# A change to a kernel

A Trainium2 kernel in Tile. Each change is traced through the code before it is run; then its result is given, and at the end why.

## The inputs

The reference program's inputs, by name, type and shape:

~~~text
L0_attn_x: float32 [4, 512, 128]
L0_attn_wq: float32 [128, 128]
L0_attn_wk: float32 [128, 128]
L0_attn_wv: float32 [128, 128]
L0_attn_wgq: float32 [128, 64]
L0_attn_wgk: float32 [128, 64]
L0_attn_wgv: float32 [128, 64]
L0_attn_r_out_w: float32 [64, 128]
L0_attn_gate_local_w: float32 [16, 8]
L0_attn_gate_remote_w: float32 [16, 8]
L0_attn_w_out: float32 [128, 128]
L0_ffn_w_gate: float32 [352, 128]
L0_ffn_w_up: float32 [352, 128]
L0_ffn_w_down: float32 [128, 352]
L1_attn_w_q: float32 [128, 1024]
L1_attn_w_k: float32 [128, 1024]
L1_attn_w_v: float32 [128, 1024]
L1_attn_w_u: float32 [1024, 128]
L1_attn_b_u: float32 [128]
L1_ffn_w1_w: float32 [512, 128]
L1_ffn_w1_s: float32 [512]
L1_ffn_w2_w: float32 [512, 128]
L1_ffn_w2_s: float32 [512]
L1_ffn_h1_w: float32 [512, 512]
L1_ffn_h1_s: float32 [512]
L1_ffn_h2_w: float32 [512, 512]
L1_ffn_h2_s: float32 [512]
L1_ffn_w3_w: float32 [128, 512]
L1_ffn_w3_s: float32 [128]
L2_attn_Wqkv: float32 [128, 384]
L2_attn_Wproj: float32 [128, 128]
L2_attn_lambda_q1: float32 [64]
L2_attn_lambda_k1: float32 [64]
L2_attn_lambda_q2: float32 [64]
L2_attn_lambda_k2: float32 [64]
L2_ffn_Wqkv: float32 [6, 128, 3072]
L2_ffn_q_scale: float32 [6, 64]
L2_ffn_k_scale: float32 [6, 64]
L2_ffn_Wo: float32 [6, 1024, 128]
L2_ffn_ln_g: float32 [6, 128]
L2_ffn_ln_b: float32 [6, 128]
L2_ffn_W1: float32 [6, 128, 682]
L2_ffn_b1: float32 [6, 682]
L2_ffn_W2: float32 [6, 341, 128]
L2_ffn_b2: float32 [6, 128]
L3_attn_A: float32 [128, 16, 16]
L3_attn_Bp: float32 [128, 16]
L3_attn_Cp: float32 [128, 16]
L3_attn_Dp: float32 [128]
L3_attn_Wg: float32 [128, 128]
L3_attn_bg: float32 [128]
L3_attn_gamma: float32 [128]
L3_attn_beta: float32 [128]
L3_ffn_wqkv: float32 [2, 128, 1536]
L3_ffn_q_scale: float32 [2, 64]
L3_ffn_k_scale: float32 [2, 64]
L3_ffn_wo: float32 [2, 512, 128]
L3_ffn_ln_g: float32 [2, 128]
L3_ffn_ln_b: float32 [2, 128]
L3_ffn_w1: float32 [2, 128, 682]
L3_ffn_b1: float32 [2, 682]
L3_ffn_w2: float32 [2, 341, 128]
L3_ffn_b2: float32 [2, 128]
~~~

## The kernel

This version passes the check below. Parts that the changes do not touch are left out, as marked.

~~~python
import math
from contextlib import ExitStack
import numpy as np
import concourse.bass as bass
import concourse.tile as tile
from concourse import mybir
F32 = mybir.dt.float32
BF16 = mybir.dt.bfloat16
AF = mybir.ActivationFunctionType
ALU = mybir.AluOpType
AX = mybir.AxisListType
PSUM = bass.MemoryType.PSUM
DRAM = bass.MemoryType.DRAM
B, S, D = 4, 512, 128
NTOK = B * S
NT = S // 128
# ... lines 17 to 20 left out
HID = 341
HID_TILES = ((0, 128), (128, 128), (256, 85))
L2F = dict(depth=6, heads=16, window=32)
L3F = dict(depth=2, heads=8, window=64)
NCOLS = 13
class Net:
    def __init__(self, tc, ctx, a, out):
        self.tc, self.nc, self.a, self.out = tc, tc.nc, a, out
        self.ctx, nc = ctx, self.nc
        self.pool = lambda name, bufs=1, **kw: tc.tile_pool(name=name, bufs=bufs, **kw)
# ... lines 31 to 36 left out
        self.mean = core[:, 128:256]
        self.flip = core[:, 256:384]
        self.row = core[0:4, 384:896].rearrange("k (q p) -> k q p", q=4)
        self.eps = self.keep.tile([128, 1], F32, name="eps")
        nc.vector.memset(self.eps, 1e-5)
        self.xn = self.keep.tile([128, NTOK], F32, name="xn")
        self.turn = 0
    def stream(self, src, s=None):
        stack = ExitStack()
        pool = stack.enter_context(self.pool("stream"))
        self.xT = pool.tile([128, NTOK], F32, name="xT")
        self.sT = pool.tile([128, NTOK], F32, name="sT")
        for b in range(B):
            self.nc.sync.dma_start(self.tok(self.xT, b), self.tok(src, b))
            if s is not None:
                self.nc.scalar.dma_start(self.tok(self.sT, b), self.tok(s, b))
        return stack
    def scratch(self):
        stack = ExitStack()
# ... lines 56 to 64 stand in the diff
        return hb
    @staticmethod
    def tok(t, b):
        return t[:, b * S : (b + 1) * S]
    def load(self, pool, src, shape=None, name=None, tag="", queue=None):
        t = pool.tile(list(shape or src.shape), F32, name=name, tag=tag or name)
        (queue or self.nc.sync).dma_start(t, src)
        return t
    def copy(self, out, in_):
        self.turn ^= 1
        if self.turn:
            self.nc.vector.tensor_copy(out, in_)
        else:
            self.nc.scalar.copy(out, in_)
    def S2(self):
        return self.psS.tile([128, 2, 512], F32, name="S", tag="S")
    def T(self):
        return self.psT.tile([128, 4, 128], F32, name="T", tag="T")
    def M(self):
        return self.psM.tile([128, 512], F32, name="M", tag="M")
    def mm(self, out, lhsT, rhs, start=True, stop=True):
        self.nc.tensor.matmul(out, lhsT, rhs, start=start, stop=stop)
# ... lines 87 to 89 left out
    def layernorm(self, dst, src, gamma=None, beta=None):
        nc = self.nc
        m = self.M()
        self.mm(m, self.mean, src)
        xc = self.tmp.tile([128, S], F32, name="ln_xc", tag="ln_xc")
        nc.vector.tensor_tensor(xc, src, m, ALU.subtract)
        sq = self.tmp.tile([128, S], F32, name="sq", tag="sq")
        nc.scalar.activation(sq, xc, AF.Square)
        v = self.T().rearrange("p a b -> p (a b)")
        for q in range(NT):
            self.mm(v[:, q : q + 1], sq[:, q * 128 : (q + 1) * 128], self.mean[:, 0:1])
        sd = self.small.tile([128, NT], F32, name="ln_sd", tag="ln_sd")
        nc.scalar.activation(sd, v[:, 0:NT], AF.Sqrt, bias=self.eps)
        rstd = self.small.tile([128, NT], F32, name="ln_r", tag="ln_r")
        nc.vector.reciprocal(rstd, sd)
        t = self.T()
        self.transpose(t[0:NT, 0, :], rstd)
        rows = self.small.tile([NT, 128], F32, name="ln_rows", tag="ln_rows")
        nc.vector.tensor_copy(rows, t[0:NT, 0, :])
        bc = self.M()
        for q in range(NT):
            self.mm(bc[:, q * 128 : (q + 1) * 128], self.row[:, q, :], rows)
        if gamma is None:
            nc.vector.tensor_tensor(dst, xc, bc, ALU.mult)
        else:
            nc.vector.scalar_tensor_tensor(xc, xc, gamma, bc, ALU.mult, ALU.mult)
            nc.gpsimd.tensor_scalar(dst, xc, beta, None, ALU.add)
    def norm_x(self):
        for b in range(B):
            self.layernorm(self.tok(self.xn, b), self.tok(self.xT, b))
    def combine(self, b, f, scale=1.0, last=False):
        nc = self.nc
        g = self.tmp.tile([128, S], F32, name="gate", tag="rot")
        nc.scalar.activation(g, f, AF.Silu, scale=scale)
# ... lines 124 to 135 left out
    def local_latent_attention(self):
        nc, a, tok = self.nc, self.a, self.tok
        scale = 1.0 / math.sqrt(8.0)
        with self.pool("l0c") as C, self.pool("l0w", 2) as W:
# ... lines 140 to 149 left out
            k0 = self.load(C, a["k_l0"], name="k_l0", queue=nc.scalar)
# ... lines 151 to 164 left out
            for b in range(B):
# ... lines 166 to 178 left out
                V = W.tile([128, NT, 128], F32, name="l0_V")
# ... lines 180 to 218 left out
                for q in range(NT):
# ... lines 220 to 226 left out
                    P = W.tile([128, 16, 160], F32, name="l0_P")
# ... lines 228 to 252 left out
                    for g in range(4):
                        PT = W.tile([128, 5, 128], F32, name="l0_PT")
# ... lines 255 to 290 left out
                    PT = W.tile([128, 4, 128], F32, name="l0_PLT")
# ... lines 292 to 402 left out
    def causal_attention(self):
        nc, a, tok = self.nc, self.a, self.tok
        scale = 1.0 / 64.0
        tiles = (((0, 3, 0),), ((1, 3, 0),), ((0, 2, 0), (0, 0, 384)), ((1, 2, 0), (1, 0, 384)), ((0, 1, 0), (1, 1, 256)))
        with self.pool("l1c") as C, self.pool("l1w", 2) as W, self.pool("l1p", 4) as PP, \
                self.pool("l1ps", 3, space=PSUM) as PS, self.pool("l1po", 2, space=PSUM) as PO:
            S2 = lambda: PS.tile([128, 2, 512], F32, name="S", tag="S")
# ... lines 410 to 415 left out
            def values(b):
                V = W.tile([128, NT, 1024], F32, name="l1_V")
                for t in range(NT):
                    p = S2()
                    for n in range(2):
                        self.mm(
                            p[:, n, :], tok(self.xn, b)[:, t * 128 : (t + 1) * 128], w[:, 2048 + 512 * n : 2560 + 512 * n]
                        )
                    self.copy(V[:, t, :], p.rearrange("p a b -> p (a b)"))
                return V
# ... lines 426 to 434 left out
            def softmax(QK, tile_):
# ... lines 436 to 441 left out
                P = PP.tile([128, 2, S], F32, name="l1_P")
# ... lines 443 to 471 left out
            def turn(P, PT, tile_):
                t = S2()
                tv = t.rearrange("p e (i q) -> p e i q", q=128)
                for i in range(4):
                    for e in range(2):
                        self.transpose(tv[:, e, i, :], P[:, e, 128 * i : 128 * i + 128])
                for u, q, c in tile_:
                    self.copy(PT[u][:, :, 0 : q + 1, 128 * q : 128 * q + 128], tv[:, :, c // 128 : c // 128 + q + 1, :])
            def weigh(PT, V, OT, hp):
                o = PO.tile([128, S], F32, name="o", tag="o")
                for k in range(NT):
                    for e in range(2):
                        h = 2 * hp + e
                        nc.tensor.matmul(
                            o[64 * e : 64 * e + 64, 128 * k :], V[:, k, 64 * h : 64 * h + 64], PT[:, e, k, 128 * k :],
                            start=k == 0, stop=True, skip_group_check=k > 0,
                        )
                self.copy(OT[:, hp, :], o)
            def finish(b, OT):
# ... lines 491 to 494 left out
            units = [(b, g, i) for b in range(B) for g in range(4) for i in range(5)]
            rows, quads, made = {}, {}, {}
# ... lines 497 to 501 left out
            for i in range(len(units) + 2):
# ... lines 503 to 507 left out
                if i >= 2:
                    b, g, t = units[i - 2]
                    if t == 0:
                        PT = [PP.tile([128, 2, NT, S], F32, name="l1_PT", bufs=3) for _ in range(2)]
                    turn(made.pop(i - 2), PT, tiles[t])
                    if t == 4:
                        for u in range(2):
                            weigh(PT[u], *rows[b], 2 * g + u)
                        if g == 3:
                            finish(b, rows[b][1])
    def ternary_ffn(self):
        nc, a = self.nc, self.a
        with self.pool("f1c") as C, self.pool("f1w", 2) as W:
            w1 = self.load(C, a["l1_w1T"], name="f1_w1")
            w2 = self.load(C, a["l1_w2T"], name="f1_w2")
# ... lines 523 to 526 left out
            for b in range(B):
                xb = self.tok(self.xn, b)
                h = W.tile([128, 4, S], F32, name="f1_ha")
                for t in range(4):
                    p = self.S2()
                    self.mm(p[:, 0, :], w1[:, t * 128 : (t + 1) * 128], xb)
                    self.mm(p[:, 1, :], w2[:, t * 128 : (t + 1) * 128], xb)
                    z = W.tile([128, S], F32, name="f1_z")
                    nc.scalar.activation(z, p[:, 0, :], AF.Silu, scale=sc[:, t : t + 1])
                    nc.vector.scalar_tensor_tensor(h[:, t, :], p[:, 1, :], sc[:, 4 + t : 5 + t], z, ALU.mult, ALU.mult)
                for i, w in enumerate((h1, h2)):
                    g = W.tile([128, 4, S], F32, name=f"f1_h{i}")
                    for t in range(4):
                        p = self.M()
# ... lines 541 to 543 left out
                        nc.scalar.activation(g[:, t, :], p, AF.Gelu, scale=sc[:, c : c + 1])
                    h = g
                p = self.M()
                for k in range(4):
                    self.mm(p, w3[:, k, :], h[:, k, :], k == 0, k == 3)
                self.combine(b, p, scale=sc[:, 16:17])
    def diff_attention(self):
        with ExitStack() as stack:
            pool = lambda name, bufs=1, **kw: stack.enter_context(self.pool(name, bufs, **kw))
            d = _DiffAttention(
                self, pool("l2c"), pool("l2w", 2), pool("l2p", 3), pool("l2ps", 3, space=PSUM), pool("l2po", 2, space=PSUM),
                pool("l2d", 2, space=DRAM),
            )
            for i in range(5):
                run = []
                if i < 4:
                    run.append((d.maxima(i), 28))
                if i:
                    run.append((d.outputs(i - 1), 28))
                merge(run)
            d.project()
# ... lines 565 to 581 stand in the diff
            cols = self.load(C, a["l3_cols"], name="l3_cols")
            blk = self.load(C, a["k_blk8"], name="l3_blk", queue=nc.scalar)
            wg = self.load(C, a["l3_WgT"], name="l3_wg")
            hpad = DR.tile([128, 640], F32, name="l3_hpad")
            with self.pool("l3h") as H, self.pool("l3a", 2) as A:
                p1 = A.tile([128, 16, 128], F32, name="l3_pow")
                nc.gpsimd.memset(p1, 0.0)
                av = a["L3_attn_A"].rearrange("(g e) n m -> e n g m", e=8)
# ... lines 590 to 593 left out
                p1T = A.tile([128, 16, 128], F32, name="l3_powT")
                for g in range(0, 16, 4):
# ... lines 596 to 598 left out
                    self.copy(p1T[:, g : g + 4, :], t)
# ... lines 600 to 602 left out
                while True:
                    per = min(16, 512 // m)
                    for g0 in range(0, 16, per):
                        p = self.M()
                        for j in range(per):
                            self.mm(p[:, j * m : (j + 1) * m], p1[:, g0 + j, :], W[:, g0 + j, 0:m])
                        self.copy(W[:, g0 : g0 + per, m : 2 * m], p[:, 0 : per * m].rearrange("p (g u) -> p g u", u=m))
# ... lines 610 to 612 left out
                    p2 = A.tile([128, 16, 128], F32, name="l3_pow")
                    p2T = A.tile([128, 16, 128], F32, name="l3_powT") if 2 * m < S else None
                    for g0 in range(0, 16, 4):
                        for dst, l, r in ((p2, p1T, p1), (p2T, p1, p1T)):
                            if dst is None:
                                continue
# ... lines 619 to 621 left out
                            self.copy(dst[:, g0 : g0 + 4, :], t)
# ... lines 623 to 625 left out
                nc.vector.tensor_tensor(
                    cm[:, :, 0:8], blk.unsqueeze(1).to_broadcast([128, 16, 8]),
                    bc[:, 1, :].unsqueeze(2).to_broadcast([128, 16, 8]), ALU.mult,
                )
                cm = cm.rearrange("p g c -> p (g c)")
                p = self.M()
# ... lines 632 to 636 left out
                nc.vector.tensor_scalar(h[:, 127:128], p[:, 0:1], cols[:, 0:1], 1.0, ALU.add, ALU.add)
                nc.sync.dma_start(hpad, h)
            with self.pool("l3w", 2) as W, self.pool("l3t", 3) as TP:
# ... lines 640 to 657 left out
                ys = C.tile([128, 16, 128], F32, name="l3_ys")
# ... lines 659 to 681 left out
    def run(self):
        with self.stream(self.a["xT"]):
            with self.scratch():
                self.norm_x()
                self.local_latent_attention()
                self.fp4_swiglu()
                self.norm_x()
            self.causal_attention()
            with self.scratch():
                self.ternary_ffn()
                self.norm_x()
            self.diff_attention()
            dram = self.ctx.enter_context(self.pool("dram", space=DRAM))
            away = [dram.tile([128, NTOK], F32, name=n) for n in ("away_x", "away_s")]
            for t, d in zip((self.xT, self.sT), away):
                self.nc.sync.dma_start(d, t)
        self.transformer("l2", consts="k_l2", **L2F)
        with self.stream(*away):
            with self.scratch():
                for b in range(B):
                    self.combine(b, self.tok(self.xn, b))
                self.norm_x()
                self.recurrence()
            self.transformer("l3", consts="k_l3", **L3F)
            with self.scratch():
                for b in range(B):
                    self.combine(b, self.tok(self.xn, b), last=True)
def merge(run):
    run, totals = [g for g, _ in run], [t for _, t in run]
    done = [0.0] * len(run)
    while run:
        i = min(range(len(run)), key=lambda k: done[k])
        try:
            done[i] += next(run[i]) / totals[i]
        except StopIteration:
            del run[i], done[i], totals[i]
class _DiffAttention:
    BANKS = (((0, 0, 0),), ((1, 0, 0),), ((0, 1, 0), (0, 3, 384)), ((1, 1, 0), (1, 3, 384)), ((0, 2, 0), (1, 2, 256)))
    def __init__(self, net, C, W, PP, PS, PO, DR):
        self.net, self.nc, self.W, self.PP, self.PS, self.PO, self.DR = net, net.nc, W, PP, PS, PO, DR
# ... lines 722 to 749 left out
        self.made = {}
    def S2(self):
        return self.PS.tile([128, 2, 512], F32, name="S", tag="S")
    def mask(self, out):
        self.nc.tensor.matmul(out, self.identb, self.later, start=False, stop=True, skip_group_check=True)
    def maxima(self, quarter):
        net, nc, W = self.net, self.nc, self.W
# ... lines 757 to 780 left out
        V = W.tile([128, 8, 128], F32, name="l2_V")
# ... lines 782 to 823 left out
        self.made[quarter] = QT, KT, V
        yield 1
    def outputs(self, quarter):
        net, nc = self.net, self.nc
        QT, KT, V = self.made.pop(quarter)
        scale = 1.0 / math.sqrt(8.0)
        def values(m, bank, P):
            for e, i, c in bank:
                n = 128 * (4 - i)
                for b in range(B):
                    x = 32 * (2 * (b % 2) + e)
                    nc.tensor.matmul(
                        o[b // 2][x : x + 32, S - n : S], V[:, 4 * (m // 2) + i, 32 * b : 32 * b + 32],
                        P[b // 2][:, b % 2, c : c + n], start=i == 0, stop=True, skip_group_check=i > 0,
                    )
        for m in range(4):
            g = m // 2
            o = [self.PO.tile([128, S], F32, name="o", tag="o") for _ in range(2)]
            ready = None
            for bank in self.BANKS:
# ... lines 844 to 852 left out
                P = []
                for u in range(2):
                    P.append(self.PP.tile([128, 2, S], F32, name="l2_P", bufs=6))
                    nc.scalar.activation(P[u], s[u], AF.Exp, scale=scale)
                    for _, _, c in bank:
                        d = P[u][:, :, c : c + 128]
# ... lines 859 to 861 left out
                yield 1
                if ready:
                    values(m, *ready)
                ready = bank, P
            values(m, *ready)
            yield 1
            t = self.S2()
            for u in range(2):
                os = self.W.tile([128, S], F32, name="l2_os")
                net.copy(os, o[u])
                for q in range(NT):
                    net.transpose(t[:, u, 128 * q : 128 * q + 128], os[:, 128 * q : 128 * q + 128])
            tv = t.rearrange("p u (x d) -> p (u x) d", d=32)
            r = self.W.tile([128, 32], F32, name="l2_r")
            nc.vector.reciprocal(r, tv[:, :, 8])
            second = r.rearrange("p (x e) -> p x e", e=2)[:, :, 1]
            nc.vector.tensor_scalar(second, second, self.neg_lam, None, ALU.mult)
            pr = self.W.tile([128, 32, 8], F32, name="l2_pr")
            nc.vector.tensor_tensor(pr, tv[:, :, 0:8], r.unsqueeze(2).to_broadcast([128, 32, 8]), ALU.mult)
            pv = pr.rearrange("p (u q b e) d -> p u q b e d", u=2, q=NT, b=2)
            f = 32 * quarter + 8 * m
            for u in range(2):
                nc.gpsimd.tensor_tensor(
                    self.att[:, 2 * u : 2 * u + 2, :, f : f + 8].rearrange("p b q d -> p q b d"),
                    pv[:, u, :, :, 0, :], pv[:, u, :, :, 1, :], ALU.add,
                )
            yield 1
    def project(self):
        net, nc = self.net, self.nc
        sT = net.sT.rearrange("p (b c q) -> p b c q", b=B, q=NT)
        for b in range(B):
            t = self.S2()
# ... lines 894 to 900 left out
            nc.vector.tensor_copy(y, t[:, 1, :])
            p = self.PO.tile([128, S], F32, name="o", tag="o")
            net.mm(p, self.wp, y)
            net.copy(sT[:, b].rearrange("p c q -> p q c"), p.rearrange("p (q c) -> p q c", q=NT))
class _Transformer:
    def __init__(self, net, pre, heads, window, pools, consts):
        self.net, self.nc, self.a, self.pre = net, net.nc, net.a, pre
        self.heads, self.W, self.inner = heads, window, heads * 64
# ... lines 909 to 915 stand in the diff
        self.cols = net.load(C, a[pre + "cols"], name=pre + "_cols")
        k = net.load(C, a[consts][:, 0:288], name=pre + "_k", queue=nc.scalar)
        self.sel, self.spread, self.cen = k[:, 0:32], k[:, 32:160], k[:, 160:288]
        n = NT // self.T
        self.mask = C.tile([128, n, 512], BF16, name=pre + "_mask")
        nc.gpsimd.dma_start(self.mask, a[consts][:, 288 : 288 + 512 * n].rearrange("p (t n) -> p t n", t=n))
        self.identb = C.tile([128, 128], BF16, name=pre + "_identb")
        nc.vector.tensor_copy(self.identb, net.ident)
        self.ve = [C.tile([128, self.NU, 1024 // self.NB], F32, name=f"{pre}_ve{i}") for i in range(2)]
        for i in range(2 if self.split else 1):
# ... lines 926 to 932 stand in the diff
    def first(self):
# ... lines 934 to 939 stand in the diff
        return self.cols[:, l * NCOLS + i : l * NCOLS + i + 1]
    def part(self, kind, l, gp):
        key = kind, l, gp
        if key not in self.weights:
            nc, a, pre = self.nc, self.a, self.pre
            if kind == "qk":
                t = self.WT.tile([128, 1024], F32, name=pre + "_wqk", bufs=2)
                nc.sync.dma_start(t, a[pre + "Wqkv"][l][:, 1024 * gp : 1024 * (gp + 1)])
            elif kind == "v":
                t = self.WT.tile([128, 512], F32, name=pre + "_wv", bufs=2)
                c = 2 * self.inner + 512 * gp
                nc.sync.dma_start(t, a[pre + "Wqkv"][l][:, c : c + 512])
            else:
                t = self.WT.tile([128, 4, 128], F32, name=pre + "_wo", bufs=2)
                nc.sync.dma_start(t, a[pre + "Wo"][l][512 * gp : 512 * (gp + 1)].rearrange("(t p) n -> p t n", p=128))
            self.weights[key] = t
        return self.weights[key]
    def tables(self, l, i):
        if ("tab", l, i) not in self.weights:
            nc, pre = self.nc, self.pre
            tab = self.TB.tile([128, 2, 2, S], F32, name=pre + "_tab")
            nc.scalar.dma_start(tab, self.a["k_rot_" + pre][:, 4 * i : 4 * i + 4, :].rearrange("p (m h) s -> p m h s", m=2))
            for h in range(2):
                v = tab[:, :, h, :]
                nc.vector.tensor_scalar(v, v, self.col(l, 9 + 2 * i + h), None, ALU.mult)
            self.weights["tab", l, i] = tab
        return self.weights["tab", l, i]
    def ff_weights(self, l):
        if ("ff", l) not in self.weights:
            nc, a, pre, WT = self.nc, self.a, self.pre, self.WT
            w1 = WT.tile([128, 2 * HID], F32, name=pre + "_w1", bufs=1)
            nc.sync.dma_start(w1, a[pre + "W1"][l])
            w2 = WT.tile([128, 3, 128], F32, name=pre + "_w2", bufs=1)
            for j, (k0, rows) in enumerate(HID_TILES):
                nc.sync.dma_start(w2[0:rows, j, :], a[pre + "W2"][l, k0 : k0 + rows])
            self.weights["ff", l] = w1, w2
        return self.weights["ff", l]
# ... lines 977 to 1026 stand in the diff
        vo = self.VP.tile([128, n, 1024 // self.NB], F32, name=self.pre + "_vo")
        step = 1024 // (1024 // self.NB)
        for u0 in range(0, n, step):
            p = self.S2()
            pv = p.rearrange("p a (b c) -> p (a b) c", c=1024 // self.NB)
            for u in range(u0, u0 + step):
# ... lines 1033 to 1044 stand in the diff
            nc.sync.dma_start(ve[lo:hi, 1:n, :], vo[lo:hi, 0 : n - 1, :])
            if tp:
                nc.sync.dma_start(ve[lo:hi, 0, :], self.last_vo[lo:hi, n - 1, :])
        self.last_vo = vo
        return vo
    def window(self, c):
        W, odd = self.W, S // 2
# ... lines 1052 to 1060 stand in the diff
        for t in range(T):
            for g in range(2):
                for h in range(2):
                    for bl in range(self.NB):
                        for e in range(2):
                            r = slice(32 * (2 * j + e), 32 * (2 * j + e) + 32)
                            c = self.NB * (T * tp + t) + bl
                            k0, step = self.window(c)
                            kt = qk[gp, g, 1][r, h, :]
                            kw = bass.AP(kt.tensor, kt.offset + k0, [list(kt.ap[0]), [step, 2], [1, W]])
                            net.nc.tensor.matmul(
                                sv[W * bl : W * bl + W, e, t, g, :].rearrange("p (s k) -> p s k", s=2),
                                qk[gp, g, 0][r, h, W * c : W * c + W], kw,
# ... lines 1074 to 1080 stand in the diff
        nc.vector.tensor_reduce(mx, flat, axis=AX.X, op=ALU.max)
        P = self.PP.tile([128, T, 2, 2, 2 * W], F32, name=self.pre + "_P")
        Pv = P.rearrange("p t g e k -> p e (t g) k")
        for e in range(2):
            nc.vector.tensor_tensor(
                Pv[:, e], s[:, e, :].rearrange("p (n k) -> p n k", k=2 * W),
                mx[:, e * n // 2 : (e + 1) * n // 2].unsqueeze(2).to_broadcast([128, n // 2, 2 * W]), ALU.subtract,
            )
        Pf = P.rearrange("p t g e k -> p (t g e k)")
        nc.scalar.activation(Pf, Pf, AF.Exp, scale=8.0)
        rs = net.stat(n, "rs")
# ... lines 1092 to 1127 stand in the diff
                nc.vector.tensor_tensor(
                    On[:, :, e, :], o[:, e, :].rearrange("p (n d) -> p n d", d=64),
                    rv[:, :, e].unsqueeze(2).to_broadcast([128, 2 * T, 64]), ALU.mult,
                )
        else:
            nc.vector.tensor_tensor(
# ... lines 1134 to 1210 stand in the diff
    c = {}
    rows = np.zeros((128, 4, 128), f)
    for q in range(4):
        rows[q, q] = 1.0
    c["k_core"] = np.concatenate(
        [np.eye(128), np.full((128, 128), 1.0 / 128), np.eye(128)[::-1], rows.reshape(128, 512)], 1
    )
    j = np.arange(160)[None]
# ... lines 1219 to 1228 left out
    for name, t in (("l2", L2F), ("l3", L3F)):
        w = t["window"]
        sel = np.zeros((128, 32), f)
        spread = np.zeros((128, 128), f)
        for r in range(4):
            sel[32 * r : 32 * r + 32, r] = 1.0
            spread[r::32, 32 * r : 32 * r + 32] = 1.0
        cen = np.eye(128) - 1.0 / 128
# ... lines 1237 to 1246 left out
        c["k_" + name] = np.concatenate([sel, spread, cen, mask.reshape(128, -1)], 1)
        c["k_rot_" + name] = _rotary(w // 2, w)
    return {k: np.ascontiguousarray(v, dtype=f) for k, v in c.items()}
def _rotary(per_power, window):
# ... lines 1251 to 1257 left out
    scale = base[None].astype(np.float64) ** power[:, None].astype(np.float64)
    cos, sin = np.cos(freqs.astype(np.float64)), np.sin(freqs.astype(np.float64))
    order = t.astype(int).reshape(-1, 2, window).transpose(1, 0, 2).reshape(-1)
    q = [cos * scale, cos * scale, sin * scale, -sin * scale]
    k = [x[order] for x in (cos / scale, cos / scale, sin / scale, -sin / scale)]
# ... lines 1263 to 1284 left out
    for part in v:
# ... lines 1286 to 1306 left out
    for pre, src, names in (
        ("l2", "L2_ffn_", ("Wqkv", "Wo", "W1", "W2")),
        ("l3", "L3_ffn_", ("wqkv", "wo", "w1", "w2")),
    ):
# ... lines 1311 to 1332 left out
~~~

## The check

Each version is built for the chip and then run in the instruction-level simulator with its race detector on. The run must end, and the outputs must be finite and agree with the reference within bounds. A version can fail by a data race, a semaphore race, a deadlock, NaN or inf, wrong values, a read of memory that it has not written, or a refusal by the build. The simulator fills memory that was never written with NaN and refuses most reads of bytes that still belong to an earlier tile. Tile gives a tile its slot at its first write; tiles of one tag take their slots in the order in which the code first writes them, while other ready work may be reordered; a deadlock over slots is found when the kernel is built. The race detector takes semaphore waits and drains, with what follows from them, as order. Queue order serves between TensorE's matmuls and transposes, except in the row-tile case below; on another engine it does not order a compute instruction's write after an earlier compute instruction's read, whatever the distance. It also counts as data races, when nothing orders them, two engines on one PSUM bank and 32-partition quadrant, reads included; two matmuls from different row tiles of one tiling mode into one bank and quadrant; and two Pool instructions in which different Q7 cores both read or both write the same 16 partitions, the cores being counted from each operand's start partition. A wait on an engine's compute instruction covers its earlier compute instructions. Most reads of SBUF or PSUM bytes last written under another tensor's name are refused, padding included.

## Change 1, to the kernel above

~~~diff
--- before.py
+++ after.py
@@ -56,9 +56,9 @@
         self.tmp = stack.enter_context(self.pool("tmp", 2))
         self.psS, self.psT, self.psM = (stack.enter_context(self.pool(n, 2, space=PSUM)) for n in ("psS", "psT", "psM"))
         return stack
-    def shifted(self, yb, pool, bufs):
+    def shifted(self, yb, pool, name, bufs):
         nc = self.nc
-        hb = pool.tile([128, S], F32, name="hb", tag="hb", bufs=bufs)
+        hb = pool.tile([128, S], F32, name=name, tag=name, bufs=bufs)
         nc.gpsimd.memset(hb[64:128, 0:1], 0.0)
         nc.vector.tensor_copy(hb[0:64, :], yb[0:64, :])
         nc.vector.tensor_copy(hb[64:128, 1:S], yb[64:128, 0 : S - 1])
@@ -565,17 +565,13 @@
     def transformer(self, pre, depth, heads, window, consts):
         with ExitStack() as stack:
             pool = lambda name, bufs=1, **kw: stack.enter_context(self.pool(pre + name, bufs, **kw))
-            pools = [pool("ps", 3, space=PSUM), pool("pm", 2, space=PSUM), pool("c"), pool("tab", 3), pool("w")]
+            pools = [pool("ps", 2, space=PSUM), pool("pa", 1, space=PSUM), pool("pm", 2, space=PSUM), pool("c"), pool("tab", 3), pool("w")]
             pools += [pool("qk", 12 if heads == 16 else 8), pool("v", 2), pool("p", 2), pool("t", 2)]
             t = _Transformer(self, pre, heads, window, pools, consts)
             t.exp_tables()
             rows = [(l, b) for l in range(depth) for b in range(B)]
-            for i in range(len(rows) + 2):
-                run = []
-                for n, make in enumerate((t.queries_keys, t.attention, t.feed_forward)):
-                    if 0 <= i - n < len(rows):
-                        run.append((make(*rows[i - n]), t.weights_of[n]))
-                merge(run)
+            with self.tc.manual_schedule(engines={mybir.EngineType.PE}):
+                t.run(rows)
     def recurrence(self):
         nc, a = self.nc, self.a
         with self.pool("l3c") as C, self.pool("l3d", 1, space=DRAM) as DR:
@@ -909,7 +905,7 @@
         self.GP = heads // 8
         self.NB = 128 // window
         self.split = self.NB == 4
-        self.PS, self.PM, C, self.TB, self.WT, self.QK, self.VP, self.PP, self.TP = pools
+        self.PS, self.PA, self.PM, C, self.TB, self.WT, self.QK, self.VP, self.PP, self.TP = pools
         nc, a = self.nc, self.a
         self.T = 4 if self.split else 2
         self.NU = self.T * 64 // window
@@ -926,7 +922,7 @@
             for lo, hi in self.second():
                 nc.gpsimd.memset(self.ve[i][lo:hi, 0, :], 0.0)
         self.made, self.weights = {}, {}
-        self.weights_of = (10.0 * self.GP, 25.2 * self.GP if self.split else 25.0, 9.4)
+        self.ready = self.done = self.fed = 0
         self.y = net.xn
     def second(self):
         return ((32, 64), (96, 128)) if self.split else ((64, 128),)
@@ -934,6 +930,8 @@
         return ((0, 32), (64, 96)) if self.split else ((0, 64),)
     def S2(self):
         return self.PS.tile([128, 2, 512], F32, name="S", tag="S")
+    def A2(self):
+        return self.PA.tile([128, 2, 512], F32, name="A", tag="A")
     def M(self):
         return self.PM.tile([128, 512], F32, name="M", tag="M")
     def col(self, l, i):
@@ -977,50 +975,89 @@
     def exp_tables(self):
         tc = self.net.tc
         tc.keep_in_program_order(self.nc.scalar.preload_act_table_set("natural_log_exp_and_others"))
-    def queries_keys(self, l, b):
+    def run(self, rows):
+        n = len(rows)
+        passes = [self.queries_keys(rows), self.attention(rows), self.feed_forward(rows)]
+        at = [0.0, 1.0, 2.4]
+        held = [True, True, True]
+        while passes:
+            free = [i for i in range(len(passes)) if held[i] is True or held[i]()]
+            i = min(free, key=lambda k: at[k])
+            try:
+                got = next(passes[i])
+            except StopIteration:
+                del passes[i], at[i], held[i]
+                continue
+            held[i] = True
+            if callable(got):
+                held[i] = got
+            else:
+                at[i] += got
+    def queries_keys(self, rows):
         net, nc, W = self.net, self.nc, self.W
-        hb = net.shifted(net.tok(self.y, b), self.TP, 3)
-        hk = hb.rearrange("p (u s k) -> p s u k", s=2, k=W)
-        made = {}
-        self.made[l, b] = hb, made
-        for gp in range(self.GP):
+        piece = 0.86 / (10.2 * self.GP)
+        parts = [(n, l, b, gp) for n, (l, b) in enumerate(rows) for gp in range(self.GP)]
+        finish = None
+        for k, (n, l, b, gp) in enumerate(parts):
+            if gp == 0:
+                yield lambda: self.fed > n - B
+                hb = net.shifted(net.tok(self.y, b), self.TP, "hb", 2)
+                hk = hb.rearrange("p (u s k) -> p s u k", s=2, k=W)
+                self.made[l, b] = hb, {}
+            made = self.made[l, b][1]
+            yield lambda: self.done >= k - 2
             w = self.part("qk", l, gp)
-            n2 = self.M()
             sq = []
-            for i in range(2):
+            for x in range(4):
+                i, g = divmod(x, 2)
                 tab = self.tables(l, i)
-                for g in range(2):
-                    p = self.S2()
-                    for h in range(2):
-                        c = 128 * (4 * g + 2 * i + h)
-                        o = p[:, h, :]
-                        net.mm(o.rearrange("p (s u k) -> p s u k", s=2, k=W) if i else o, w[:, c : c + 128], hk if i else hb)
-                        yield 0.86
-                    sq.append(self.TP.tile([128, 2, S], F32, name="sqp", bufs=4))
-                    nc.scalar.activation(sq[-1], p, AF.Square)
-                    t = self.QK.tile([128, 2, S], F32, name=self.pre + "_qk")
-                    nc.vector.tensor_tensor(t, p, tab[:, 0], ALU.mult)
-                    m = self.TP.tile([128, 2, S], F32, name="rotp", bufs=1)
-                    nc.vector.tensor_tensor(m, p, tab[:, 1], ALU.mult)
-                    nc.gpsimd.tensor_tensor(t, t, m[:, ::-1, :], ALU.add)
-                    made[gp, g, i] = t
-            for h in range(2):
-                for x in range(4):
-                    net.mm(n2[32 * x : 32 * x + 32, :], self.sel, sq[x][:, h, :], h == 0, h == 1)
-                yield 1.0
-            rn = self.TP.tile([128, S], F32, name="rn", bufs=1)
-            nc.vector.tensor_scalar(rn, n2, 1e-24, None, ALU.max)
-            nc.scalar.activation(rn, rn, AF.Ln)
-            nc.scalar.activation(rn, rn, AF.Exp, scale=-0.5)
-            for i in range(2):
                 p = self.S2()
-                for g in range(2):
-                    r = slice(64 * i + 32 * g, 64 * i + 32 * g + 32)
-                    net.mm(p[:, g, :], self.spread[r], rn[r])
-                for g in range(2):
-                    t = made[gp, g, i]
-                    nc.vector.tensor_tensor(t, t, p[:, g, :].unsqueeze(1).to_broadcast([128, 2, S]), ALU.mult)
-                yield 0.6
+                for h in range(2):
+                    c = 128 * (4 * g + 2 * i + h)
+                    o = p[:, h, :]
+                    net.mm(o.rearrange("p (s u k) -> p s u k", s=2, k=W) if i else o, w[:, c : c + 128], hk if i else hb)
+                if finish and x == 0:
+                    next(finish)
+                sq.append(self.TP.tile([128, 2, S], F32, name="sqp", bufs=4))
+                nc.scalar.activation(sq[-1], p, AF.Square)
+                t = self.QK.tile([128, 2, S], F32, name=self.pre + "_qk")
+                nc.vector.tensor_tensor(t, p, tab[:, 0], ALU.mult)
+                m = self.TP.tile([128, 2, S], F32, name="rotp", bufs=1)
+                nc.vector.tensor_tensor(m, p, tab[:, 1], ALU.mult)
+                nc.gpsimd.tensor_tensor(t, t, m[:, ::-1, :], ALU.add)
+                made[gp, g, i] = t
+                yield (4 if finish and x == 0 else 2) * piece
+                if finish and x > 0:
+                    next(finish, None)
+                    yield 0.6 * piece
+            finish = self.norms(sq, [made[gp, g, i] for i in range(2) for g in range(2)])
+        yield 0.0
+        for _ in finish:
+            yield 0.0
+    def norms(self, sq, tiles):
+        net, nc = self.net, self.nc
+        n2 = self.M()
+        for h in range(2):
+            for x in range(4):
+                net.mm(n2[32 * x : 32 * x + 32, :], self.sel, sq[x][:, h, :], h == 0, h == 1)
+        rn = self.TP.tile([128, S], F32, name="rn", bufs=1)
+        nc.vector.tensor_scalar(rn, n2, 1e-24, None, ALU.max)
+        nc.scalar.activation(rn, rn, AF.Ln)
+        nc.scalar.activation(rn, rn, AF.Exp, scale=-0.5)
+        yield
+        yield
+        for i in range(2):
+            p = self.S2()
+            for g in range(2):
+                r = slice(64 * i + 32 * g, 64 * i + 32 * g + 32)
+                net.mm(p[:, g, :], self.spread[r], rn[r])
+            for g in range(2):
+                t = tiles[2 * i + g]
+                nc.vector.tensor_tensor(t, t, p[:, g, :].unsqueeze(1).to_broadcast([128, 2, S]), ALU.mult)
+            if i == 0:
+                yield
+        self.ready += 1
+        yield
     def values(self, w, hb, tp, ve):
         net, nc = self.net, self.nc
         n = self.NU
@@ -1033,12 +1070,11 @@
                 if self.split:
                     for e in range(2):
                         net.mm(pv[64 * e : 64 * e + 64, u - u0, :], hb[:, 64 * u : 64 * u + 64], w[:, 256 * e : 256 * e + 256])
-                    yield 0.45
                 else:
                     c = 128 * (n * tp + u)
                     net.mm(pv[:, u - u0, :], hb[:, c : c + 128], w)
-                    yield 0.86
             nc.scalar.copy(vo[:, u0 : u0 + step, :], pv)
+            yield 1.72
         for lo, hi in self.first():
             nc.sync.dma_start(ve[lo:hi], vo[lo:hi])
         for lo, hi in self.second():
@@ -1052,9 +1088,10 @@
         if c % 2:
             return c // 2 * W, odd
         return (c // 2 * W, odd - W) if c else (0, odd)
-    def scores(self, qk, gp, tp, j):
+    def scores(self, u):
         net, nc, W, T = self.net, self.nc, self.W, self.T
-        s = self.S2()
+        qk, gp, tp, j = u["qk"], u["gp"], u["tp"], u["j"]
+        s = self.A2()
         for e in range(2):
             net.mm(s[:, e, :], self.identb, self.mask[:, tp, :])
         sv = s.rearrange("p e (t g k) -> p e t g k", t=T, g=2)
@@ -1074,7 +1111,7 @@
                                 start=False, stop=True, skip_group_check=True,
                                 tile_position=(r.start, W * bl),
                             )
-                yield 0.62
+                yield
         n = 4 * T
         flat = s.rearrange("p e (n k) -> p (e n) k", k=2 * W)
         mx = net.stat(n, "mx")
@@ -1092,36 +1129,38 @@
         nc.vector.tensor_reduce(rs, P.rearrange("p t g e k -> p (t g e) k"), axis=AX.X, op=ALU.add)
         r = net.stat(n, "r")
         nc.vector.reciprocal(r, rs)
-        return P, r
-    def weighted(self, P, r, vo, ve, tp, j, OT):
-        net, nc, W, T = self.net, self.nc, self.W, self.T
+        u["P"], u["r"] = P, r
+    def turn(self, u):
+        net, P = self.net, u["P"]
         t = self.S2().rearrange("p a (b q) -> p (a b) q", q=128)
         Pc = P.rearrange("p t g e k -> p (t g) (e k)") if self.split else P.rearrange("p t g e k -> p (t g e) k")
         for i in range(8):
             net.transpose(t[:, i, :], Pc[:, i, :])
-        PT = self.PP.tile([128, 8, 128], F32, name=self.pre + "_PT")
-        nc.scalar.copy(PT, t)
-        yield 0.9
+        u["PT"] = self.PP.tile([128, 8, 128], F32, name=self.pre + "_PT")
+        self.nc.scalar.copy(u["PT"], t)
+    def weigh(self, u):
+        net, nc, W, T = self.net, self.nc, self.W, self.T
+        tp, j, r, PT, vo, ve = (u[k] for k in ("tp", "j", "r", "PT", "vo", "ve"))
         On = self.PP.tile([128, 2 * T, 2, 64], F32, name=self.pre + "_On", bufs=1)
-        o = self.S2() if self.split else self.M()
+        o = self.A2() if self.split else self.M()
         for i in range(2 * T):
             g = i % 2
             for bl in range(self.NB):
                 c = self.NB * (T * tp + i // 2) + bl
-                v, u = (vo if c % 2 else ve), c // 2 - tp * self.NU
+                v, w = (vo if c % 2 else ve), c // 2 - tp * self.NU
                 for e in range(2):
                     if self.split:
                         rows, d = slice(64 * e, 64 * e + 64), 64 * (2 * g + j)
                         net.mm(
                             o[W * bl : W * bl + W, e, 64 * i : 64 * i + 64], PT[rows, i, W * bl : W * bl + W],
-                            v[rows, u, d : d + 64],
+                            v[rows, w, d : d + 64],
                         )
                     else:
                         n, d = 2 * i + e, 64 * (4 * g + 2 * j + e)
                         net.mm(
-                            o[W * bl : W * bl + W, 64 * n : 64 * n + 64], PT[:, n, W * bl : W * bl + W], v[:, u, d : d + 64]
+                            o[W * bl : W * bl + W, 64 * n : 64 * n + 64], PT[:, n, W * bl : W * bl + W], v[:, w, d : d + 64]
                         )
-            yield 0.3 if self.split else 0.15
+            yield
         rv = r.rearrange("p (n e) -> p n e", e=2)
         if self.split:
             for e in range(2):
@@ -1134,77 +1173,131 @@
                 On.rearrange("p n e d -> p (n e) d"), o.rearrange("p (n d) -> p n d", d=64),
                 r.unsqueeze(2).to_broadcast([128, 4 * T, 64]), ALU.mult,
             )
+        u["On"] = On
+    def turn_back(self, u):
+        net, T, On = self.net, self.T, u["On"]
         t = (self.S2() if self.split else self.M().unsqueeze(1)).rearrange("p a (b q) -> p (a b) q", q=128)
         for i in range(2 * T):
             net.transpose(t[:, i, :], On[:, i].rearrange("p e d -> p (e d)"))
-        ov = OT.rearrange("p (g j) (t q) -> p j g t q", j=2, t=T)
+        ov = u["OT"].rearrange("p (g j) (t q) -> p j g t q", j=2, t=T)
         tv = t.rearrange("p (t g) q -> p g t q", g=2)
         for g in range(2):
-            nc.scalar.copy(ov[:, j, g], tv[:, g])
-        yield 0.9 if self.split else 0.45
-    def attention(self, l, b):
+            self.nc.scalar.copy(ov[:, u["j"], g], tv[:, g])
+    def output(self, u):
+        net, T, tp = self.net, self.T, u["tp"]
+        wo = self.part("o", u["l"], u["gp"])
+        p = self.M()[:, 0 : 128 * T]
+        for t in range(4):
+            net.mm(p, wo[:, t, :], u["OT"][:, t, :], t == 0, t == 3)
+        ys = net.tok(self.y, u["b"])[:, 128 * T * tp : 128 * T * (tp + 1)]
+        self.nc.vector.tensor_tensor(ys, ys, p, ALU.add)
+    def attention(self, rows):
+        n = NT // self.T
+        units = [
+            dict(l=l, b=b, gp=gp, tp=tp, j=j)
+            for l, b in rows for gp in range(self.GP) for tp in range(n) for j in range(2)
+        ]
+        of_row = len(units) // len(rows)
+        of_part = of_row // self.GP
+        piece = 1.0 / (of_row * (12.6 if self.split else 6.3))
+        step, many = (0.62, 2 * self.T)
+        for i in range(len(units) + 2):
+            u = units[i] if i < len(units) else None
+            last = units[i - 1] if 0 < i <= len(units) else None
+            older = units[i - 2] if i > 1 else None
+            if u:
+                if i % of_row == 0:
+                    yield lambda: (u["l"], u["b"]) in self.made
+                    hb, qk = self.made.pop((u["l"], u["b"]))
+                u["qk"] = qk
+                yield lambda: self.ready > i // of_part
+                work = self.scores(u)
+                for k in range(many // 2):
+                    next(work)
+                    yield step * piece
+            if last:
+                self.turn(last)
+                yield 0.9 * piece
+            if u:
+                for _ in work:
+                    yield step * piece
+            if older:
+                self.turn_back(older)
+                yield 0.9 * piece
+            if last:
+                for _ in self.weigh(last):
+                    yield (0.3 if self.split else 0.15) * piece
+            if u:
+                if u["j"] == 0:
+                    u["ve"] = self.ve[u["gp"] if self.split else u["tp"]]
+                    v = self.values(self.part("v", u["l"], u["gp"]), hb, u["tp"], u["ve"])
+                    u["vo"] = yield from scaled(v, piece)
+                    u["OT"] = self.TP.tile([128, 4, 128 * self.T], F32, name=self.pre + "_OT", bufs=1)
+                else:
+                    for k in ("ve", "vo", "OT"):
+                        u[k] = last[k]
+            if older and older["j"] == 1:
+                self.output(older)
+                yield (3.44 if self.split else 1.72) * piece
+                older.clear()
+            if older is not None and (i - 1) % of_part == 0:
+                self.done += 1
+    def feed_forward(self, rows):
         net, nc = self.net, self.nc
-        hb, qk = self.made.pop((l, b))
-        yb = net.tok(self.y, b)
-        n = NT // self.T
-        units = [(gp, tp, j) for gp in range(self.GP) for tp in range(n) for j in range(2)]
-        ready = {}
-        for i in range(len(units) + 1):
-            if i < len(units):
-                gp, tp, j = units[i]
-                P = yield from self.scores(qk, gp, tp, j)
-                if j == 0:
-                    ve = self.ve[gp if self.split else tp]
-                    vo = yield from self.values(self.part("v", l, gp), hb, tp, ve)
-                    OT = self.TP.tile([128, 4, 128 * self.T], F32, name=self.pre + "_OT", bufs=1)
-                ready[i] = (*P, vo, ve, tp, j, OT)
-            if i:
-                yield from self.weighted(*ready[i - 1])
-                gp, tp, j = units[i - 1]
+        piece = 0.86 / 9.5
+        for n, (l, b) in enumerate(rows):
+            yield lambda: self.done >= (n + 1) * self.GP
+            w1, w2 = self.ff_weights(l)
+            yb = net.tok(self.y, b)
+            hb = net.shifted(yb, self.TP, "hf", 1)
+            p = self.M()
+            net.mm(p, self.cen, hb)
+            sq = self.TP.tile([128, S], F32, name="ffs", bufs=1)
+            nc.scalar.activation(sq, p, AF.Square)
+            nc.vector.tensor_copy(hb, p)
+            yield piece
+            p = self.M()
+            net.mm(p, net.mean, sq)
+            nc.scalar.activation(sq, p, AF.Ln, bias=net.eps)
+            nc.scalar.activation(sq, sq, AF.Exp, scale=-0.5)
+            nc.vector.tensor_tensor(hb, hb, sq, ALU.mult)
+            nc.vector.tensor_scalar(hb, hb, self.col(l, 0), self.col(l, 1), ALU.mult, ALU.add)
+            yield piece
+            u = [self.TP.tile([128, S], F32, name="ffu", bufs=3) for _ in HID_TILES]
+            for j in range(3):
+                p = self.S2()
+                for x in range(2):
+                    k, gate = (2 * j + x) % 3, 2 * j + x < 3
+                    k0, r = HID_TILES[k]
+                    c = k0 + (HID if gate else 0)
+                    net.mm(p[0:r, x, :], w1[:, c : c + r], hb)
+                    if gate:
+                        nc.scalar.activation(u[k][0:r], p[0:r, x, :], AF.Identity, bias=self.col(l, 5 + k)[0:r])
                 if j == 1:
-                    o = ready[i - 1][-1]
-                    wo = self.part("o", l, gp)
-                    p = self.M()[:, 0 : 128 * self.T]
-                    for t in range(4):
-                        net.mm(p, wo[:, t, :], o[:, t, :], t == 0, t == 3)
-                        yield 0.86 if self.split else 0.43
-                    ys = yb[:, 128 * self.T * tp : 128 * self.T * (tp + 1)]
-                    nc.vector.tensor_tensor(ys, ys, p, ALU.add)
-    def feed_forward(self, l, b):
-        net, nc = self.net, self.nc
-        w1, w2 = self.ff_weights(l)
-        yb = net.tok(self.y, b)
-        hb = net.shifted(yb, self.TP, 3)
-        p = self.S2()
-        net.mm(p[:, 0, :], self.cen, hb)
-        sq = self.TP.tile([128, S], F32, name="ffg", bufs=1)
-        nc.scalar.activation(sq, p[:, 0, :], AF.Square)
-        yield 0.86
-        net.mm(p[:, 1, :], net.mean, sq)
-        rstd = self.TP.tile([128, S], F32, name="ffu", bufs=3)
-        nc.scalar.activation(rstd, p[:, 1, :], AF.Ln, bias=net.eps)
-        nc.scalar.activation(rstd, rstd, AF.Exp, scale=-0.5)
-        nc.vector.tensor_tensor(hb, p[:, 0, :], rstd, ALU.mult)
-        nc.vector.tensor_scalar(hb, hb, self.col(l, 0), self.col(l, 1), ALU.mult, ALU.add)
-        yield 0.86
-        u = []
-        for j, (k0, rows) in enumerate(HID_TILES):
-            p = self.S2()
-            net.mm(p[0:rows, 0, :], w1[:, k0 : k0 + rows], hb)
-            net.mm(p[0:rows, 1, :], w1[:, HID + k0 : HID + k0 + rows], hb)
-            yield 1.72
-            g = self.TP.tile([128, S], F32, name="ffg", bufs=1)
-            nc.scalar.activation(g[0:rows], p[0:rows, 1, :], AF.Gelu, bias=self.col(l, 5 + j)[0:rows])
-            u.append(self.TP.tile([128, S], F32, name="ffu", bufs=3))
-            nc.vector.scalar_tensor_tensor(
-                u[j][0:rows], p[0:rows, 0, :], self.col(l, 2 + j)[0:rows], g[0:rows], ALU.add, ALU.mult
-            )
-        self.exp_tables()
-        p = self.M()
-        for j, (k0, rows) in enumerate(HID_TILES):
-            net.mm(p, w2[0:rows, j, :], u[j][0:rows], j == 0, j == 2)
-        nc.vector.scalar_tensor_tensor(yb, p, self.col(l, 8), yb, ALU.add, ALU.add)
-        yield 2.6
+                    for k, (_, r) in enumerate(HID_TILES):
+                        nc.scalar.activation(u[k][0:r], u[k][0:r], AF.Gelu)
+                    self.exp_tables()
+                for x in range(2):
+                    k = 2 * j + x - 3
+                    if k >= 0:
+                        r = HID_TILES[k][1]
+                        nc.vector.scalar_tensor_tensor(
+                            u[k][0:r], p[0:r, x, :], self.col(l, 2 + k)[0:r], u[k][0:r], ALU.add, ALU.mult
+                        )
+                yield 2 * piece
+            p = self.M()
+            for j, (k0, r) in enumerate(HID_TILES):
+                net.mm(p, w2[0:r, j, :], u[j][0:r], j == 0, j == 2)
+            nc.vector.scalar_tensor_tensor(yb, p, self.col(l, 8), yb, ALU.add, ALU.add)
+            self.fed = n + 1
+            yield 3 * piece
+def scaled(pieces, by):
+    while True:
+        try:
+            weight = next(pieces)
+        except StopIteration as stop:
+            return stop.value
+        yield weight * by
 def _constants():
     f = np.float32
     p = np.arange(128)[:, None]
~~~

### Trace

1. Inventory, in diff order.
 - `shifted` takes a name: tags `hb` (bufs 2) and `hf` (bufs 1) instead of one `hb` with 3.
 - Pools: `ps` goes from 3 to 2, `pa` is new with 1, `pm` stays 2. TensorE is placed under `manual_schedule`.
 - `PA`/`A2` are new. `weights_of` gives way to the counters `ready`, `done`, `fed`.
 - `run` is a new interleaver with clocks `at = [0.0, 1.0, 2.4]`.
 - `queries_keys` is now one generator over all rows, with `norms` split out of it. The norms of a part run inside the next part.
 - `values` has one yield per S tile. `scores` uses tag A.
 - `turn`, `weigh`, `turn_back` and `output` are split out. `attention` is pipelined over three units.
 - `feed_forward` reuses `hf`, `ffs` and `ffu`. `scaled` is a helper.

2. PSUM space. S takes 2 x 2 banks, A takes 1 x 2 and M takes 2 x 1, so 4 + 2 + 2 = 8 banks, the whole of PSUM. In l2 the scores and the `weigh` output share the single A slot. `scores(u)` finishes before `weigh(last)` is written and the next scores come after, so uses follow code order. This closes.

3. Can `run` find nobody free? Attention of part a waits on `self.ready > i // of_part`, which is set by `self.ready += 1` while part a+1 is at x = 3. Part a+1 waits on `self.done >= k - 2`, so done >= a-1. With `(i - 1) % of_part == 0`, done becomes a-1 at i = of_part(a-1)+1, before the first unit of part a. No circular hold arises. The last part is drained by `for _ in finish`.

4. QK slots, l2: 12 tiles are 3 parts of 4. Part k reuses part k-3, and done >= k-2 covers parts 0 to k-3. This closes by the gate. In l3 8 tiles are 2 parts, so part k reuses part k-2, which the gate does not cover. There only the clocks separate them. The same question applies to `hb`.

5. Question: in l3, is every read of row k's `hb` issued before row k+2's `hb` is needed on TensorE? `"hb", 2` gives two slots, so row k+2 takes row k's slot. Its readers are the query matmuls and `values`, which reads `hb[:, c : c + 128]` with `c = 128 * (n * tp + u)`. With T = 2 and n = 2 in attention, a row has four units (tp, j). `values` runs at units 4k and 4k+2, so unit 4k+2 holds the last read. The queries gate `fed > n - B` says nothing of row n-2's attention. `done >= k - 2` covers only rows up to k-3. The clocks decide.

6. Queries clock, l3 (GP = 1): piece = 0.86/10.2 = 0.084314. Part 0 yields 4 x 2 = 8 pieces = 0.67451. Each later part yields 4 + 3 x 2.6 = 11.8 pieces = 0.99490. Row k+2 starts at 0.67451 + 0.99490(k+1) = 1.66941 + 0.99490k.

7. Attention clock, l3: piece = 1/(4 x 6.3) = 1/25.2.
 - Scores: 2T = 4 yields of 0.62 = 2.48.
 - `turn` is 0.9, `turn_back` 0.9, and `weigh` is 4 x 0.15 = 0.6.
 - `values`: NU = 2 and step = 2, one yield of 1.72 on j = 0. Output: 1.72 when the older unit has j = 1.
 - Unit 0: 2.48 + 1.72 = 4.2. Unit 1: 2.48 + 0.9 + 0.6 = 3.98. From unit 2 on: 6.6 each.

 A row therefore costs 26.4/25.2 = 1.0476, more than the queries' 0.9949, so attention falls behind by 0.0527 a row. In l2 a full unit averages 4.96 + 0.9 + 0.9 + 2.4 + 1.72 + 1.72 = 12.6, matching its constant. The 6.3 of l3 does not match its 6.6.

8. The last `values` of row k is issued when the attention clock stands at 1 + (4.2 + 3.98 + 2.48 + 0.9 + 0.9 + 0.6 + 26.4k)/25.2 = 1.51825 + 1.04762k.
 - k = 0: 1.518 against queries 1.669, issued first.
 - k = 1: 2.566 against 2.664, first.
 - k = 2: 3.613 against 3.659, first.
 - k = 3: 4.6611 against 4.6541, not first.

9. Does a hold shift this? A held pass keeps its clock. Attention of row 3 waits for ready > 3, raised near the end of part 4. The queries clock then ends at 4.6541, and attention bursts while its clock is the smaller. The weigh yields of unit 14 leave it at 4.6492 and then 4.6552. At 4.6552 it exceeds 4.6541 and queries is picked, before unit 14 reaches `values`.

10. Are row 5's gates open then? `self.fed > n - B` needs fed >= 2. done = 2 falls at unit 9, clock about 3.42, and feed-forward row 1 sets `fed` near clock 4.12, before 4.6541. `done >= 3` was reached at unit 13. Both are open and the queries clock is unchanged by a lambda yield, so row 5 emits at once: `shifted(... "hb", 2)`, then `net.mm(... w[:, c : c + 128], hk if i else hb)`.

11. Waits. The first write of row 5's `hb` needs a slot. Rows 3 and 4 hold both, and row 4's attention has not begun. Row 3's slot is released after all its accessors, unit 14's `values` matmuls among them. These stand behind row 5's query matmul in TensorE's code order, which `manual_schedule(engines={mybir.EngineType.PE})` imposes. The query matmul waits for `hb`, `hb` waits for the slot, and the slot waits for a matmul behind the query matmul: a cycle.

12. Same count for l2: row k+2 starts at (23.6(k+2) - 3.8) x 0.042157 = 1.830 + 0.9949k. The last `values` group of row k is issued at 1 + (8.4 + 8.26 + 9.16 + 1.72)/50.4 = 1.546, plus k. Over 24 rows the gap shrinks by 0.0051 a row from 0.283 and stays positive. l2 closes.

13. Other places. The QK slots of l3: part 2 writes its first tile before the second half of unit 3's scores is issued, but after x = 0 the queries clock jumps 0.337 and those scores follow with no TensorE wait on the tile. `sqp` has 4 slots: `next(finish)` issues the readers of the old four before the new `sq.append`. In feed-forward, `hf` and `ffu` are written and read in order within a row, and the partial rows `[0:r]` are written before they are read. `nc.gpsimd` operands stay in SBUF.

14. Forecast: the slot cycle over `hb` at row 5 of l3 depends on no timing of the chip, only on the emission clocks and TensorE's fixed order. It is found at build as a deadlock. The residual doubt is how strictly the manual order binds, and the small margin of 0.007 on the clock. No race or wrong value was found ahead of it.

Verdict before the run: it deadlocks (chance of passing: 22 in 100).

### Result

The version deadlocked.

~~~text
DeadlockException: Deadlock detected!
Tile l3_w1_44152 (needed by I-44153, InstDMACopy from kernel.py::969) is waiting for a slot of tag 'l3_w1' (without tag= or offset=, a tile's tag is its name) of pool 'l3w' (bufs=1); all of that tag's slots are held by l3_w1_42287.
Tile l3_w2_44154 (needed by I-44155, InstDMACopy from kernel.py::972) is waiting for a slot of tag 'l3_w2' (without tag= or offset=, a tile's tag is its name) of pool 'l3w' (bufs=1); all of that tag's slots are held by l3_w2_42289.
Tile hb_43316 (needed by I-43317, InstMemset from kernel.py::62) is waiting for a slot of tag 'hb' (without tag= or offset=, a tile's tag is its name) of pool 'l3t' (bufs=2); all of that tag's slots are held by hb_42407, hb_42850.
Tile hf_43684 (needed by I-43685, InstMemset from kernel.py::62) is waiting for a slot of tag 'hf' (without tag= or offset=, a tile's tag is its name) of pool 'l3t' (bufs=1); all of that tag's slots are held by hf_43216.
If the tiles on a line above must be live at the same time, raise bufs= for their tag or give some of them another tag.
  line 1422, in kernel: with tile.TileContext(nc) as tc, ExitStack() as ctx:
~~~

## Trying a fix

Step 11 found it: hb_43316 is row 5's tile, hb_42407 and hb_42850 are those of rows 3 and 4, and the w1, w2 and hf lines queue behind. Row n must wait for row n-2's scores, which also covers step 4's ungated QK reuse.

~~~diff
--- before.py
+++ after.py
@@ -923,5 +923,5 @@
                 nc.gpsimd.memset(self.ve[i][lo:hi, 0, :], 0.0)
         self.made, self.weights = {}, {}
-        self.ready = self.done = self.fed = 0
+        self.ready = self.done = self.fed = self.scored = 0
         self.y = net.xn
     def second(self):
@@ -1001,5 +1001,5 @@
         for k, (n, l, b, gp) in enumerate(parts):
             if gp == 0:
-                yield lambda: self.fed > n - B
+                yield lambda: self.fed > n - B and self.scored >= n - 1
                 hb = net.shifted(net.tok(self.y, b), self.TP, "hb", 2)
                 hk = hb.rearrange("p (u s k) -> p s u k", s=2, k=W)
@@ -1222,4 +1222,6 @@
                 for _ in work:
                     yield step * piece
+                if (i + 1) % of_row == 0:
+                    self.scored += 1
             if older:
                 self.turn_back(older)
~~~

The last scores of row n-2 follow its last `values` and precede row n's `shifted`, so both `hb` and QK reuse become ordered on TensorE. Attention of row n-2 needs only norms finished during row n-1, so the hold cannot be circular; waiting for `done >= n - 1` would be. No space is added. Later positions in the interleaving move, and an unseen race or another slot cycle in l3 remains possible. Chance of passing: 82 in 100.

The patched version passed the check.

The run confirms that this order breaks the cycle; it was not run on a chip. The patch cures the fault and gives up some emission overlap between row n's queries and row n-2's last scores. For `hb` alone, row n-2's last `values` would be enough. "waiting for `done >= n - 1` would be" circular holds in l3 only: in l2 `done` counts two parts a row. No run tested the QK reuse alone.

## Why change 1 failed

Slots of a tag go at first write, in code order; that rule is Tile's, and `manual_schedule` adds TensorE's fixed order. A TensorE instruction that waits for the new tile, directly or through other work, must therefore follow the slot's last TensorE reader in the code. A new tile on which no earlier TensorE instruction waits, as with the QK tiles of step 13, may be emitted sooner. Emission clocks do not guarantee that, while a counter raised after the reader does. The kernel before the change had three `hb` buffers for both users and no manual schedule.

On a chip. The build stops while the instructions are being ordered, so no program exists and nothing reaches a chip.

The trace in hindsight. Steps 5 to 11 decided it. The recount gives 0.67451 + 4 x 0.99490 = 4.6541 for row 5's queries and 1 + (13.06 + 79.2)/25.2 = 4.6611 for row 3's last `values`. Done = 3 falls at unit 13's end, clock 4.467, and `fed` reaches 2 near 4.12, so both gates were open.

The result settles step 14's doubt about how strictly the order binds and whether the 0.007 margin holds. It names no `l3_qk` tile, so it shows no cycle over the QK slots of step 13. The patched version's gate makes their reuse wait in l3 as well. That l2 stays clear (step 12) fits a result naming only l3 tags.

To carry over. When an interleaver emits into an engine held to code order, check for each rotating tag that the reused slot's last reader on that engine stands in the code before every instruction of that engine that waits for the new tile; a gate raised after the reader makes sure of it. Estimated clock weights, here 6.6 spent against 6.3 assumed, give no such guarantee.
